# A change to a kernel

A Trainium2 kernel in raw Bass. Each change is traced through the code before it is run; then its result is given, and at the end why.

## The inputs

From the reference program:

~~~python
kernel_name = 'mk_cond_resid_d1_seqx_r2_6b83ad'
~~~

The reference program's inputs, by name, type and shape:

~~~text
x: float32 [16, 512, 512]
itok_BxS_0_999: int32 [16, 512]
itok_BxS_0_4: int32 [16, 512]
cond_512: float32 [16, 256]
cond_64: float32 [16, 64]
fside_Bx32_0: float32 [16, 32]
mask_BxS_ik0: int32 [16, 512]
L0_cond_pw_g: float32 [500, 512]
L0_cond_pw_b: float32 [500, 512]
L0_cond_cp_g: float32 [5, 512]
L0_cond_cp_b: float32 [5, 512]
L0_cond_tm_g: float32 [5, 512]
L0_cond_tm_b: float32 [5, 512]
L0_cond_ms_g: float32 [3, 512]
L0_cond_ms_b: float32 [3, 512]
L0_cond_mem_W1: float32 [256, 512]
L0_cond_mem_b1: float32 [512]
L0_cond_mem_W2: float32 [512, 512]
L0_cond_mem_b2: float32 [512]
L0_cond_mem_g: float32 [512]
L0_cond_mem_be: float32 [512]
L0_cond_noi_W1: float32 [64, 512]
L0_cond_noi_b1: float32 [512]
L0_cond_noi_W2: float32 [512, 512]
L0_cond_noi_b2: float32 [512]
L0_cond_noi_g: float32 [512]
L0_cond_noi_be: float32 [512]
L0_cond_res_W1: float32 [32, 512]
L0_cond_res_b1: float32 [512]
L0_cond_res_W2: float32 [512, 512]
L0_cond_res_b2: float32 [512]
L0_cond_res_g: float32 [512]
L0_cond_res_be: float32 [512]
L0_cond_int_W1: float32 [3072, 512]
L0_cond_int_b1: float32 [512]
L0_cond_int_W2: float32 [512, 512]
L0_cond_int_b2: float32 [512]
L0_cond_int_g: float32 [512]
L0_cond_int_be: float32 [512]
L0_cond_aw: float32 [6]
~~~

## The kernel

This version passes the check below. Parts that the changes do not touch are left out, as marked.

~~~python
from contextlib import ExitStack
import numpy as np
import concourse.bass as bass
from concourse import mybir
from concourse.alu_op_type import AluOpType as ALU
BATCHES, TOKENS, D = 16, 512, 512
P = 128
TT = TOKENS // P
FT = D // P
KT = 4 * FT
AHEAD = 3
RING = 4
STAGE = 6
EPS = 1e-5
NETS = 3
CLS_HI, CLS_LO, SCL_HI, SCL_LO = 0, 32, 64, 96
ORDER = [("x", f) for f in range(FT)]
for _f in range(FT):
    ORDER += [("t", _f), ("s", _f)]
ORDER += [("h", f) for f in range(FT)]
MOD_BEFORE = [sum(kind != "x" for kind, _ in ORDER[:k]) for k in range(KT + 1)]
TR_BEFORE = [sum(kind != "s" for kind, _ in ORDER[:k]) for k in range(KT + 1)]
NORM_BEFORE = [sum(kind in "th" for kind, _ in ORDER[:k]) for k in range(KT + 1)]
MODS, TRS, NORMS = MOD_BEFORE[KT], TR_BEFORE[KT], NORM_BEFORE[KT]
SECOND_AT = {3: 0, 5: 1, 7: 2, 9: 3}
LAST_DONE = [FT * (KT - RING) + n for n in (2 * RING - 1, 2 * RING, 3 * RING, 4 * RING)]
PREP_AT = {4: (7, 8, 9), 5: (10, 11), 6: (12, 13), 7: (14, 15)}
PREP2_AT = {9: (0, 1), 10: (2, 3)}
CLASS_SUM_AT = {2: (0,), 3: (1,), 4: (5,), 5: (6, 7, 8), 6: (9, 10, 11)}
HIDDEN_AT, CLASS_TURN_AT, CLASS_AT = 4, 7, 9
NETS_AT, NETS_TURN_AT, TURN_AT, BIAS_AT = (6, 7, 8), 9, 11, (13, 14, 15)
Y_MUL_AT = {False: (0, 2, 4, 6), True: (4, 5, 6, 7)}
Y_STATS_AT = {False: (1, 3, 5, 7), True: (4, 5, 6, 7)}
Y_NORM_AT = {False: (2, 4, 6, 8), True: (5, 6, 7, 8)}
PAD_COLS = ((0, 5, (CLS_HI, CLS_LO)), (5, 3, (SCL_HI, SCL_LO)))
NB = NETS * BATCHES
def build(nc, x, ids, pid, small, small_at, scales, rows, net_vecs, pw, W1s, W2s, int_W1, int_W2, out):
    f32, f32r, i32 = mybir.dt.float32, mybir.dt.float32r, mybir.dt.int32
    ACT = mybir.ActivationFunctionType
    AX = mybir.AxisListType
    x_v = x.rearrange("b (p t) d -> b p t d", t=TT)
    out_v = out.rearrange("b (p t) d -> b p t d", t=TT)
    with ExitStack() as ctx:
        def sb(name, shape, dt=f32):
            return ctx.enter_context(nc.sbuf_tensor(name, shape, dt))
        def sem(name):
            return ctx.enter_context(nc.semaphore(name))
        x_sb = sb("x_sb", [P, TT, D])
        xhat = sb("xhat", [P, TT, D])
        y_sb = sb("y_sb", [P, TT, D])
        pw_rows = sb("pw_rows", [P, TT, 2 * D])
        xbe = sb("xbe", [P, 2, TT, D])
        xT = sb("xT", [P, 2, TOKENS])
        v_sb = sb("v_sb", [P, 2, TOKENS])
        cat_hi = sb("cat_hi", [P, RING, TOKENS], f32r)
        cat_lo = sb("cat_lo", [P, RING, TOKENS], f32r)
        z_sb = sb("z_sb", [P, FT, TOKENS])
        with ExitStack() as prologue:
            def scratch(name, shape):
                return prologue.enter_context(nc.sbuf_tensor(name, shape, f32))
            net_rows = scratch("net_rows", [NB, 3, D])
            net_h = scratch("net_h", [NB, D])
            net_hidT = scratch("net_hidT", [P, NETS * FT, BATCHES])
            net_outT = scratch("net_outT", [P, FT, NB])
            mT = scratch("mT", [P, FT, NB])
            class_cols = scratch("class_cols", [P, FT, P])
        hid_hi = sb("hid_hi", [P, FT, TOKENS], f32r)
        hid_lo = sb("hid_lo", [P, FT, TOKENS], f32r)
        w1_hi = sb("w1_hi", [P, KT, D], f32r)
# ... lines 70 to 86 left out
        xst = sb("xst", [P, TT, 6])
        xmv = sb("xmv", [P, TT, 2])
        xve = sb("xve", [P, TT])
        xrs = sb("xrs", [P, TT])
        yst = sb("yst", [P, TT, 6])
        ymv = sb("ymv", [P, TT, 2])
        yve = sb("yve", [P, TT])
# ... lines 94 to 101 left out
        def part(name, *dims):
            at, n = small_at[name]
            v = small_sb[:, at:at + n]
            return v.rearrange("p (a b) -> p a b", b=dims[0]) if dims else v
# ... lines 106 to 110 left out
        hid_ps = ctx.enter_context(nc.psum_tensor("hid_ps", [P, FT, D], f32))
        t_ps = ctx.enter_context(nc.psum_tensor("t_ps", [P, TOKENS], f32))
        g_ps = ctx.enter_context(nc.psum_tensor("g_ps", [P, TOKENS], f32))
        o_ps = ctx.enter_context(nc.psum_tensor("o_ps", [P, 2, D], f32))
# ... lines 115 to 155 left out
        xaggr = sem("xaggr")
        xve_done = sem("xve_done")
        xrs_done = sem("xrs_done")
        xhat_done = sem("xhat_done")
        ymul = sem("ymul")
        yadd = sem("yadd")
        ystat = sem("ystat")
# ... lines 163 to 165 left out
        yhat_done = sem("yhat_done")
# ... lines 167 to 174 left out
        tr_ready = sem("tr_ready")
        t_copied = sem("t_copied")
        x_hi_done = sem("x_hi_done")
        x_lo_done = sem("x_lo_done")
        picked = sem("picked")
        v_done = sem("v_done")
# ... lines 181 to 185 left out
        hid_lo_done = sem("hid_lo_done")
        second_done = sem("second_done")
        stored = [sem(f"stored{p}") for p in range(2)]
        last_stored = sem("last_stored")
        last_lo_done = sem("last_lo_done")
        def wait(eng, s, value):
            if not isinstance(value, int) or value > 0:
                eng.wait_ge(s, value)
        tiles = []
        def add(tensor, row, rows=P):
            tiles.append((tensor[row:row + rows, :], rows))
            return len(tiles) - 1
        SOURCE = {"h": 0, "t": 1, "s": 5}
# ... lines 199 to 201 left out
        MOD = []
        NET = []
        for i, (kind, f) in enumerate(ORDER[FT:]):
# ... lines 205 to 219 left out
        PE_TILES = [n for n in range(NETS * FT, len(tiles)) if not W2_0 <= n < BIAS0]
        ACT_TILES = MOD + list(range(W2_0, BIAS0))
        def used(order, n):
            return order.index(n) + 1
        def stage_wait(eng, n):
            eng.wait_ge(stage_in[n % STAGE], 16 * (n // STAGE + 1))
        def released(eng, n):
            if n in PE_TILES:
                eng.wait_ge(pe_used, used(PE_TILES, n))
            if n in ACT_TILES:
                eng.wait_ge(act_used, used(ACT_TILES, n))
            if n < NETS * FT and n % NETS:
                eng.wait_ge(dve_used, n - n // NETS)
            if n < NETS * FT and n % NETS == 0:
                eng.wait_ge(act_began, n // NETS + 1)
        block = ctx.enter_context(nc.Block())
        @block.sync
        def _(sp):
            def load_x(b):
                wait(sp, tr_ready, TRS * (b - 1) + FT)
                wait(sp, xhat_done, TT * b)
                wait(sp, xbe_done, TT * b)
                sp.dma_start(x_sb[:, :, :], x_v[b]).then_inc(x_in, 16)
            def load_ids(b):
                wait(sp, onehot_ready, b)
                for half in range(2):
                    sp.dma_start(ids_sb[64 * half:64 * half + 64, :],
                                 ids[half, b].partition_broadcast(64)).then_inc(ids_in, 16)
            def store(b, par):
                sp.wait_ge(out_ready, TT * (b + 1))
                sp.dma_start(out_v[b], xbe[:, par]).then_inc(stored[par], 16)
            sp.dma_start(small_sb[:, :], small).then_inc(small_in, 16)
            for n, (src, rows_in_tile) in enumerate(tiles):
                if n == NETS:
                    sp.dma_start(x_sb[:, :, :], x_v[0]).then_inc(x_in, 16)
                if n == NETS * (FT - 1):
                    load_ids(0)
                    sp.dma_start(tab_raw, scales).then_inc(table_in, 16)
                    sp.dma_start(pid_all[:, :], pid).then_inc(pid_in, 16)
                if n == NETS * FT + 2:
                    sp.dma_start(rows_bc[:, :, :], rows.partition_broadcast(P)).then_inc(rows_bc_in, 16)
                if n == NETW2:
                    sp.dma_start(net_rows[:, :, :], net_vecs).then_inc(net_rows_in, 16)
                if n == NETW2 + 6:
                    load_x(1)
                    load_ids(1)
                if n >= STAGE:
                    released(sp, n - STAGE)
                sp.dma_start(stage[n % STAGE][0:rows_in_tile, :], src).then_inc(stage_in[n % STAGE], 16)
            def chunk(b, par, first=False, last=False):
                if not (first or last):
                    load_x(b + 1)
                    load_ids(b + 1)
                if not first:
                    store(b - 1, 1 - par)
            chunk(0, 0, first=True)
            with sp.Fori(0, BATCHES // 2 - 1) as pair:
                b = 2 * pair + 1
                chunk(b, 1)
                chunk(b + 1, 0)
            chunk(BATCHES - 1, 1, last=True)
            for t in range(TT):
                sp.wait_ge(out_ready, TT * (BATCHES - 1) + t + 1)
                sp.dma_start(out_v[BATCHES - 1, :, t, :], xbe[:, 1, t, :]).then_inc(last_stored, 16)
            sp.wait_ge(last_stored, 16 * TT)
            for par in range(2):
                sp.wait_ge(stored[par], 16 * (BATCHES // 2 - par))
        @block.gpsimd
        def _(pool):
            def rstd(stat_sem, count, ve, ve_sem, rs, rs_sem, mv, cols, nth):
                pool.wait_ge(stat_sem, count)
                pool.tensor_tensor(ve[:, cols], mv[:, cols, 1], eps_col[:, cols], ALU.add).then_inc(ve_sem, 1)
                pool.wait_ge(ve_sem, nth)
                pool.tensor_tensor(rs[:, cols], ve[:, cols], minus_half[:, cols], ALU.pow).then_inc(rs_sem, 1)
            def x_rstd(b):
                wait(pool, xhat_done, TT * b)
                rstd(xaggr, TT * (b + 1), xve, xve_done, xrs, xrs_done, xmv, slice(0, TT), b + 1)
            def add_be(b, par):
                wait(pool, stored[par], 8 * (b - par))
                wait(pool, x_in, 16 * (b + 1))
                for t in range(TT):
                    pool.tensor_tensor(xbe[:, par, t, :], x_sb[:, t, :], be_bc, ALU.add).then_inc(xbe_done, 1)
            def pid_copy(b):
                for t in range(TT):
                    wait(pool, rows_in[t], 16 * b)
                pool.tensor_copy(pid_now[:, :], pid_all[:, bass.ds(b * TT, TT)]).then_inc(pid_ready, 1)
                pool.wait_ge(pid_ready, b + 1)
            def gather(b, t):
                wait(pool, yadd, TT * (b - 1) + t + 1)
                pool.nop(nofuse=True)
                pool.indirect_dma_start(pw_rows[:, t, :], None, pw[:, :],
                                        bass.IndirectOffsetOnAxis(ap=pid_now[:, t:t + 1], axis=0)
                                        ).then_inc(rows_in[t], 16)
            def low_part(b, kk):
                n = MODS * b + MOD_BEFORE[kk]
                if ORDER[kk][0] == "x":
                    return
                pool.wait_ge(m_hi_done, n + 1)
                pool.tensor_tensor(cat_lo[:, kk % RING, :], v_sb[:, MOD_BEFORE[kk] % 2, :],
                                   cat_hi[:, kk % RING, :].bitcast(f32), ALU.subtract).then_inc(m_lo_done, 1)
            def hidden_low(b, h):
                pool.wait_ge(hid_hi_done, FT * b + h + 1)
                pool.tensor_tensor(hid_lo[:, h, :], z_sb[:, h, :], hid_hi[:, h, :].bitcast(f32),
                                   ALU.subtract).then_inc(hid_lo_done, 1)
            pool.memset(minus_half[:, :], -0.5).then_inc(half_ready, 1)
            pool.memset(eps_col[:, :], EPS).then_inc(half_ready, 1)
            pool.wait_ge(half_ready, 2)
            pool.memset(nrs[:, :], 0.0).then_inc(hid_lo_done, FT)
            pool.memset(class_cols[:, :, :], 0.0).then_inc(cols_cleared, 1)
            def sum_low(i):
                pool.wait_ge(w_hi_done, i + 1)
                pool.tensor_tensor(w1_lo[:, i, :], z_sb[:, i % 2, :], w1_hi[:, i, :].bitcast(f32),
                                   ALU.subtract).then_inc(sum_lo_done, 1)
            for i in range(FT - 1):
                sum_low(i)
            x_rstd(0)
            sum_low(FT - 1)
            pool.wait_ge(tab_hi_done, 1)
            pool.wait_ge(sum_lo_done, FT)
            for i, base in enumerate((CLS_LO, SCL_LO, CLS_LO)):
                rows = slice(base, base + 32)
                wait(pool, tables_ready, i)
                pool.tensor_tensor(class_tab[rows, i, :], tab_raw[rows, i, :],
                                   class_tab[rows, i, :].bitcast(f32), ALU.subtract).then_inc(tables_ready, 1)
            pool.wait_ge(tables_ready, 3)
            pool.wait_ge(pid_in, 16)
# ... lines 346 to 350 left out
            def net_rstd():
                pool.wait_ge(net_stats, 1)
                pool.tensor_tensor(nrs[0:NB, 0:1], nmv[0:NB, 1:2], eps_col[0:NB, 0:1], ALU.add).then_inc(net_ve, 1)
                pool.wait_ge(net_ve, 1)
                pool.tensor_tensor(nrs[0:NB, 1:2], nrs[0:NB, 0:1], minus_half[0:NB, 0:1], ALU.pow).then_inc(net_rs, 1)
            def chunk(b, par, first=False, last=False):
                for k in range(KT):
                    kk = k + AHEAD
                    if first and kk < FT + AHEAD:
                        continue
                    if first and k == NETS_TURN_AT + 1:
                        net_rstd()
                    if kk < KT:
                        low_part(b, kk)
                    elif not last:
                        low_part(b + 1, kk - KT)
                    if not first and k < 2:
                        hidden_low(b - 1, 2 * k)
                        hidden_low(b - 1, 2 * k + 1)
                    if k in Y_STATS_AT[first]:
                        t = Y_STATS_AT[first].index(k)
                        rstd(yaggr, TT * b + t + 1, yve, yve_done, yrs, yrs_done, ymv, slice(t, t + 1), TT * b + t + 1)
                    if not first and k in (4, 6, 8, 10):
                        t = (k - 4) // 2
                        rstd(faggr, TT * (b - 1) + t + 1, fve, fve_done, frs, frs_done, fmv, slice(t, t + 1),
                             TT * (b - 1) + t + 1)
                    if not last:
                        if k == 8:
                            pid_copy(b + 1)
                        if k in (8, 9, 10, 11):
                            gather(b + 1, k - 8)
                        if k == 12:
                            x_rstd(b + 1)
                        if k == (15 if first else 14):
                            if first:
                                pool.wait_ge(act_used, MODS + FT)
                                pool.wait_ge(pe_used, len(PE_TILES))
                            add_be(b + 1, 1 - par)
                    if first and k == FT:
                        pool.wait_ge(rows_bc_in, 16)
                        add_be(0, 0)
# ... lines 392 to 402 left out
        def _(act):
# ... lines 404 to 406 left out
            def begin_sum(i):
                n = NETS * i
                stage_wait(act, n)
                wait(act, sum_lo_done, i - 1)
                act.activation(z_sb[:, i % 2, :], stage[n % STAGE], ACT.Copy, scale=w_mix[:, 2:3]).then_inc(act_began, 1)
            def prepare(i, dst, n, scale):
# ... lines 413 to 415 left out
                else:
# ... lines 417 to 422 left out
                    act.wait_ge(act_used, i - FT + 1)
                act.activation(dst, slot, ACT.Copy).then_inc(w_hi_done, 1)
            def prepare_w1(i):
                if i < FT:
                    prepare(i, w1_hi[:, i, :], None, None)
                else:
                    j = SOURCE[ORDER[i][0]]
                    prepare(i, w1_hi[:, i, :], MOD[i - FT], w_mix[:, j:j + 1])
            def prepare_w2(k):
                prepare(KT + k, w2_hi[:, k, :], W2_0 + k, 1.0)
            def nets_silu():
                act.wait_ge(pe_used, used(PE_TILES, NET[-1]))
                for i in range(NETS * FT):
                    act.activation(net_hidT[:, i, :], o_ps[:, 0, i * BATCHES:(i + 1) * BATCHES],
                                   ACT.Silu, bias=b1_cols[:, i:i + 1]).then_inc(net_silu, 1)
            def nets_copy():
                act.wait_ge(pe_used, used(PE_TILES, NETW2 + NETS * FT - 1))
                act.activation(net_outT[:, :, :].rearrange("p k b -> p (k b)"), o_ps[:, 0, 0:FT * NB],
                               ACT.Copy).then_inc(net_copied, 1)
            def make(b, kk):
                kind, f = ORDER[kk]
                if kind == "x":
                    act.wait_ge(tr_ready, TRS * b + TR_BEFORE[kk] + 1)
                    wait(act, first_done, FT * (KT * b + kk - RING + 1))
                    act.activation(cat_hi[:, kk % RING, :], t_ps[:, :], ACT.Copy).then_inc(x_hi_done, 1)
                    return
                if kind in "th":
                    act.wait_ge(tr_ready, TRS * b + TR_BEFORE[kk] + 1)
                    wait(act, v_done, MODS * b + MOD_BEFORE[kk] - (1 if (kind == "h") == (f > 0) and not (kind == "t" and f > 0) else 2))
                    act.activation(xT[:, NORM_BEFORE[kk] % 2, :], t_ps[:, :], ACT.Copy).then_inc(t_copied, 1)
                act.wait_ge(v_done, MODS * b + MOD_BEFORE[kk] + 1)
                wait(act, first_done, FT * (KT * b + kk - RING + 1))
                act.activation(cat_hi[:, kk % RING, :], v_sb[:, MOD_BEFORE[kk] % 2, :], ACT.Copy).then_inc(m_hi_done, 1)
            def hidden(b, h, tail=False):
                done = LAST_DONE[h] if tail else FT * (KT - 1) + h + 1
                act.wait_ge(first_done, FT * KT * b + done)
                act.wait_ge(hid_lo_done, FT * b + h + 1)
                act.activation(z_sb[:, h, :], hid_ps[:, h, :], ACT.Silu,
                               bias=batch_bias[:, h, bass.ds(b, 1)]).then_inc(z_done, 1)
            def hidden_high(b, h):
                act.wait_ge(z_done, FT * b + h + 1)
                act.wait_ge(second_done, TT * (b + 1))
                act.activation(hid_hi[:, h, :], z_sb[:, h, :], ACT.Copy).then_inc(hid_hi_done, 1)
            begin_sum(0)
            prepare_w1(0)
            begin_sum(1)
            make(0, 0)
            for kk in range(1, FT):
                if kk + 1 < FT:
                    begin_sum(kk + 1)
                else:
                    act.wait_ge(table_in, 16)
                    act.activation(class_tab[:, :, :], tab_raw, ACT.Copy).then_inc(tab_hi_done, 1)
                make(0, kk)
                prepare_w1(kk)
# ... lines 478 to 480 left out
            def chunk(b, first=False, last=False):
                for k in range(KT):
                    if first:
                        if k + AHEAD < FT + AHEAD:
                            continue
                        for i in PREP_AT.get(k, ()):
                            prepare_w1(i)
                        for i in PREP2_AT.get(k, ()):
                            prepare_w2(i)
                        if k == HIDDEN_AT + 1:
                            nets_silu()
                        if k == NETS_AT[-1] + 1:
                            nets_copy()
                    if not first and k == 0:
                        for h in range(FT):
                            hidden(b - 1, h)
                    kk = k + AHEAD
                    if kk < KT:
                        make(b, kk)
                    elif not last:
                        make(b + 1, kk - KT)
                    if not first and k < 2:
                        hidden_high(b - 1, 2 * k)
                        hidden_high(b - 1, 2 * k + 1)
# ... lines 505 to 514 left out
        def _(dve):
            def x_stats(b, t):
                if t == 0:
                    dve.wait_ge(x_in, 16 * (b + 1))
                dve.bn_stats(xst[:, t, :], x_sb[:, t, :]).then_inc(xstat, 1)
                dve.wait_ge(xstat, TT * b + t + 1)
                dve.nop(nofuse=True)
                dve.bn_aggr(xmv[:, t, :], xst[:, t, :]).then_inc(xaggr, 1)
            def x_norm(b, t):
                dve.wait_ge(xrs_done, b + 1)
                if t == 0:
                    wait(dve, tr_ready, TRS * (b - 1) + TR_BEFORE[KT - FT])
                    wait(dve, ymul, TT * b)
                dve.tensor_scalar(xhat[:, t, :], x_sb[:, t, :], xmv[:, t, 0:1], xrs[:, t:t + 1],
                                  ALU.subtract, ALU.mult).then_inc(xhat_done, 1)
            def y_mul(b, t):
                dve.wait_ge(rows_in[t], 16 * (b + 1))
                dve.wait_ge(xhat_done, TT * (b + 1))
                wait(dve, tr_ready, TRS * b)
                if isinstance(b, int) and b == 0 and t == 0:
                    dve.wait_ge(tables_ready, 3)
                dve.tensor_tensor(y_sb[:, t, :], xhat[:, t, :], pw_rows[:, t, 0:D], ALU.mult).then_inc(ymul, 1)
            def y_add(b, t):
                n = TT * b + t + 1
                dve.wait_ge(ymul, n)
                dve.tensor_tensor(y_sb[:, t, :], y_sb[:, t, :], pw_rows[:, t, D:2 * D], ALU.add).then_inc(yadd, 1)
                dve.wait_ge(yadd, n)
                dve.bn_stats(yst[:, t, :], y_sb[:, t, :]).then_inc(ystat, 1)
                dve.wait_ge(ystat, n)
                dve.nop(nofuse=True)
                dve.bn_aggr(ymv[:, t, :], yst[:, t, :]).then_inc(yaggr, 1)
            def y_norm(b, t):
                dve.wait_ge(yrs_done, TT * b + t + 1)
                dve.tensor_scalar(y_sb[:, t, :], y_sb[:, t, :], ymv[:, t, 0:1], yrs[:, t:t + 1],
                                  ALU.subtract, ALU.mult).then_inc(yhat_done, 1)
            def compare(b):
                dve.wait_ge(ids_in, 32 * (b + 1))
                wait(dve, picked, MODS * b)
                dve.tensor_scalar(onehot[:, :], ids_sb[:, :], cls_val[:, 0:1], None, ALU.is_equal).then_inc(onehot_ready, 1)
            def make(b, kk):
                kind, f = ORDER[kk]
                if kind == "x":
                    dve.wait_ge(x_hi_done, FT * b + f + 1)
                    dve.tensor_tensor(cat_lo[:, kk % RING, :], t_ps[:, :], cat_hi[:, kk % RING, :].bitcast(f32),
                                      ALU.subtract).then_inc(x_lo_done, 1)
                    return
                n = MODS * b + MOD_BEFORE[kk]
                dve.wait_ge(t_copied, NORMS * b + NORM_BEFORE[kk] + (kind != "s"))
                dve.wait_ge(picked, n + 1)
                wait(dve, m_lo_done, n - 1)
                slot = (NORM_BEFORE[kk] - (kind == "s")) % 2
                dve.tensor_tensor(v_sb[:, MOD_BEFORE[kk] % 2, :], g_ps[:, :], xT[:, slot, :], ALU.mult).then_inc(v_done, 1)
            def out_stats(b, t):
                n = TT * b + t + 1
                dve.wait_ge(second_done, n + TT)
                wait(dve, out_ready, n - 1)
                dve.tensor_tensor(o_sb[:, :], o_ps[:, t % 2, :], b2_bc, ALU.add).then_inc(o_done, 1)
                dve.wait_ge(o_done, n + 1)
                dve.bn_stats(fst[:, t, :], o_sb[:, :]).then_inc(fstat, 1)
                dve.wait_ge(fstat, n)
                dve.nop(nofuse=True)
                dve.bn_aggr(fmv[:, t, :], fst[:, t, :]).then_inc(faggr, 1)
                dve.wait_ge(faggr, n)
                dve.scalar_tensor_tensor(o_sb[:, :], o_sb[:, :], fmv[:, t, 0:1], g_bc,
                                         ALU.subtract, ALU.mult).then_inc(fnum, 1)
            def out_sum(b, t, par):
                n = TT * b + t + 1
                dve.wait_ge(fnum, n)
                dve.wait_ge(frs_done, n)
                dve.wait_ge(xbe_done, n)
                dve.scalar_tensor_tensor(xbe[:, par, t, :], o_sb[:, :], frs[:, t:t + 1], xbe[:, par, t, :],
                                         ALU.mult, ALU.add).then_inc(out_ready, 1)
            def hidden_parts(b, h):
                dve.wait_ge(z_done, FT * b + h + 1)
                dve.wait_ge(second_done, TT * (b + 1))
                dve.tensor_copy(hid_hi[:, h, :], z_sb[:, h, :]).then_inc(hid_hi_done, 1)
                dve.wait_ge(hid_hi_done, FT * b + h + 1)
                dve.tensor_tensor(hid_lo[:, h, :], z_sb[:, h, :], hid_hi[:, h, :].bitcast(f32),
                                  ALU.subtract).then_inc(last_lo_done, 1)
            def link(ins):
                links[0] += 1
                ins.then_inc(dve_chain, 1)
                dve.wait_ge(dve_chain, links[0])
# ... lines 598 to 606 left out
            def prepare(i, dst_hi, dst_lo):
                v = z_sb[:, i % 2, :]
                dve.wait_ge(w_hi_done, i + 1)
                dve.tensor_tensor(dst_lo, v, dst_hi.bitcast(f32), ALU.subtract).then_inc(w_lo_done, 1)
            def prepare_w1(i):
                prepare(i, w1_hi[:, i, :], w1_lo[:, i, :])
            def prepare_w2(k):
                prepare(KT + k, w2_hi[:, k, :], w2_lo[:, k, :])
            def class_pad():
                dve.wait_ge(pe_used, used(PE_TILES, MOD[-1]))
                dve.wait_ge(cols_cleared, 1)
                sums = o_ps[:, 1, 0:FT * 8].rearrange("p (k c) -> p k c", c=8)
                for at, n_cls, bases in PAD_COLS:
                    for base in bases:
                        dve.tensor_copy(class_cols[:, :, base:base + n_cls], sums[:, :, at:at + n_cls]).then_inc(cols_ready, 1)
            def class_rows():
                dve.wait_ge(class_turned, 1)
                link(dve.tensor_copy(class_bias[:, :], o_ps[:, 1, :]))
                for base in (CLS_LO, SCL_LO):
                    rows = slice(base, base + 32)
                    dve.tensor_tensor(class_bias[rows, :], o_ps[rows, 1, :], class_bias[rows, :].bitcast(f32),
                                      ALU.subtract).then_inc(class_bias_ready, 1)
            def nets_stats():
                dve.wait_ge(net_as_rows, 1)
                dve.wait_ge(net_rows_in, 16)
                link(dve.tensor_tensor(net_h[:, :], o_ps[0:NB, 1, :], net_rows[:, 0, :], ALU.add))
                link(dve.bn_stats(nst[0:NB, :], net_h[:, :]))
                dve.bn_aggr(nmv[0:NB, :], nst[0:NB, :]).then_inc(net_stats, 1)
            def nets_norm():
                dve.wait_ge(net_rs, 1)
                link(dve.tensor_scalar(net_h[:, :], net_h[:, :], nmv[0:NB, 0:1], nrs[0:NB, 1:2],
                                       ALU.subtract, ALU.mult))
                link(dve.tensor_tensor(net_h[:, :], net_h[:, :], net_rows[:, 1, :], ALU.mult))
                dve.tensor_tensor(net_h[:, :], net_h[:, :], net_rows[:, 2, :], ALU.add).then_inc(m_rows, 1)
            def nets_weigh():
                dve.wait_ge(net_turned, 1)
                turned = o_ps[:, 0, 0:FT * NB].rearrange("p (k q) -> p k q", q=NB)
                for n in range(NETS):
                    cols = slice(BATCHES * n, BATCHES * (n + 1))
                    dve.tensor_scalar(mT[:, :, cols], turned[:, :, cols], w_mix[:, 2 + n:3 + n], None,
                                      ALU.mult).then_inc(mT_ready, 1)
            def add_b1():
                dve.wait_ge(pe_used, len(PE_TILES))
                for h in range(FT):
                    dve.tensor_scalar(batch_bias[:, h, :], o_ps[:, 1, h * BATCHES:(h + 1) * BATCHES],
                                      ib1_cols[:, h:h + 1], None, ALU.add).then_inc(batch_bias_ready, 1)
            links = [0]
            dve.wait_ge(small_in, 16)
            link(dve.reduce_max(w_tmp[:, 1:2], w_mix, AX.X))
            dve.tensor_scalar(w_tmp[:, 0:1], w_tmp[:, 1:2], -1.0, None, ALU.mult).then_inc(mix_max, 1)
            dve.wait_ge(mix_exp, 1)
            link(dve.reduce_sum(w_tmp[:, 2:3], w_mix, AX.X))
            link(dve.reciprocal(w_tmp[:, 3:4], w_tmp[:, 2:3]))
            dve.tensor_scalar(w_mix, w_mix, w_tmp[:, 3:4], None, ALU.mult).then_inc(mix_ready, 1)
            dve.wait_ge(mix_ready, 1)
            for i, j in enumerate((1, 5, 0)):
                dve.tensor_scalar(shifts[:, FT * i:FT * (i + 1), :], shifts[:, FT * i:FT * (i + 1), :],
                                  w_mix[:, j:j + 1], None, ALU.mult).then_inc(shifts_ready, 1)
            for kk in range(FT):
                sum_blocks(kk)
# ... lines 667 to 669 left out
                        x_stats(0, t)
            dve.memset(w_tmp[:, 0:1], 0.0).then_inc(o_done, 1)
            compare(0)
            for t in range(TT):
                x_norm(0, t)
            for kk in range(FT, FT + AHEAD):
                make(0, kk)
                prepare_w1(kk)
            def chunk(b, par, first=False, last=False):
                for k in range(KT):
                    kk = k + AHEAD
                    if first:
                        if kk < FT + AHEAD:
                            continue
                        for j in PREP_AT.get(k, ()):
                            prepare_w1(j)
                        for j in PREP2_AT.get(k, ()):
                            prepare_w2(j)
                        if k == CLASS_TURN_AT:
                            class_pad()
                        if k == CLASS_TURN_AT + 1:
                            class_rows()
                        if k == NETS_TURN_AT + 1:
                            nets_stats()
                        if k == TURN_AT:
                            nets_norm()
                        if k == TURN_AT + 1:
                            nets_weigh()
                    if kk < KT:
                        make(b, kk)
                    elif not last:
                        make(b + 1, kk - KT)
                    if k in Y_NORM_AT[first]:
                        y_norm(b, Y_NORM_AT[first].index(k))
                    if k in Y_MUL_AT[first]:
                        y_mul(b, Y_MUL_AT[first].index(k))
                    if k in Y_STATS_AT[first]:
                        y_add(b, Y_STATS_AT[first].index(k))
                    if not first and k in (4, 6, 8, 10):
                        out_stats(b - 1, (k - 4) // 2)
                    if not first and k in (5, 7, 9, 11):
                        out_sum(b - 1, (k - 5) // 2, 1 - par)
                    if not last:
                        if k in (8, 9, 10, 11):
                            x_stats(b + 1, k - 8)
                        if k == 13:
                            compare(b + 1)
                        if k in (14, 15):
                            x_norm(b + 1, 2 * (k - 14))
                            x_norm(b + 1, 2 * (k - 14) + 1)
                if first:
                    add_b1()
            chunk(0, 0, first=True)
# ... lines 723 to 733 left out
        def _(pe):
            def shared_bank(out_at, lhsT, rhs, first_of_bank, last):
                for h in range(FT):
                    ins = pe.matmul(out_at(h), lhsT[:, h * P:(h + 1) * P], rhs,
                                    start=(first_of_bank and h == 0), stop=last, skip_group_check=True)
                return ins
            def class_sum(i):
                kind, f = ORDER[FT + i]
                at, n_cls = (5, 3) if kind == "s" else (0, 5)
                pe.wait_ge(shifts_ready, 3)
                stage_wait(pe, MOD[i])
                shared_bank(lambda h: o_ps[:, 1, 8 * h + at:8 * h + at + n_cls], stage[MOD[i] % STAGE],
                            shifts[:, FT * "tsh".index(kind) + f, 0:n_cls], i == 0,
                            i == MODS - 1).then_inc(pe_used, 1)
            def class_turn():
                pe.wait_ge(cols_ready, 4)
                for h in range(FT):
                    ins = pe.transpose(o_ps[:, 1, h * P:(h + 1) * P], class_cols[:, h, :], ident)
                ins.then_inc(class_turned, 1)
# ... lines 753 to 775 left out
            def nets_to_rows():
                pe.wait_ge(net_copied, 1)
                pe.wait_ge(class_bias_ready, 2)
                for k in range(FT):
                    ins = pe.transpose(o_ps[0:NB, 1, k * P:(k + 1) * P], net_outT[:, k, :], ident)
                ins.then_inc(net_as_rows, 1)
            def nets_turn():
                pe.wait_ge(m_rows, 1)
                for k in range(FT):
                    ins = pe.transpose(o_ps[:, 0, k * NB:(k + 1) * NB], net_h[:, k * P:(k + 1) * P], ident[0:NB, 0:NB])
                ins.then_inc(net_turned, 1)
# ... lines 787 to 794 left out
                                i == NETS * FT - 1).then_inc(pe_used, 1)
            def make(b, kk):
                kind, f = ORDER[kk]
                if kind != "s":
                    if kind == "x" and f > 0:
                        pe.wait_ge(x_lo_done, FT * b + f)
                    elif kind == "t" and f == 0:
                        pe.wait_ge(x_lo_done, FT * (b + 1))
                    else:
                        wait(pe, t_copied, NORMS * b + NORM_BEFORE[kk])
                    if kind == "x":
                        pe.wait_ge(x_in, 16 * (b + 1))
                    elif f == 0:
                        pe.wait_ge(xhat_done if kind == "t" else yhat_done, TT * (b + 1))
                    src = {"x": x_sb, "t": xhat, "h": y_sb}[kind]
                    for t in range(TT):
                        ins = pe.transpose(t_ps[:, t * P:(t + 1) * P], src[:, t, f * P:(f + 1) * P], ident)
                    ins.then_inc(tr_ready, 1)
                if kind != "x":
                    wait(pe, v_done, MODS * b + MOD_BEFORE[kk])
                    pe.wait_ge(onehot_ready, b + 1)
                    if isinstance(b, int):
                        pe.wait_ge(tables_ready, 3)
                    pe.matmul(g_ps[:, :], class_tab[:, "tsh".index(kind), f * P:(f + 1) * P], onehot[:, :],
                              start=True, stop=True).then_inc(picked, 1)
            def first_ready(b, k, bias_last=False):
                if bias_last and k < FT:
                    pe.wait_ge(sum_lo_done, k + 1)
                elif bias_last:
                    pe.wait_ge(w_lo_done, k + 1 - FT)
                if k < FT:
                    pe.wait_ge(x_lo_done, FT * b + k + 1)
                else:
                    pe.wait_ge(m_lo_done, MODS * b + MOD_BEFORE[k] + 1)
            def first_part(k, h, start):
                hi, lo = cat_hi[:, k % RING, :], cat_lo[:, k % RING, :]
                cols = slice(h * P, (h + 1) * P)
                acc = hid_ps[:, h, :]
                pe.matmul(acc, w1_hi[:, k, cols], hi, start=start, stop=False)
                pe.matmul(acc, w1_hi[:, k, cols], lo, start=False, stop=False)
                pe.matmul(acc, w1_lo[:, k, cols], hi, start=False, stop=(k == KT - 1)).then_inc(first_done, 1)
# ... lines 836 to 846 left out
            def second(b, t):
                pe.wait_ge(hid_lo_done, FT * (b + 2))
                pe.wait_ge(o_done, TT * b + t)
                for k in range(FT):
                    ins = second_part(o_ps[:, t % 2, :], t, k)
                ins.then_inc(second_done, 1)
            def second_part(acc, t, k):
                cols = slice(t * P, (t + 1) * P)
                pe.matmul(acc, hid_hi[:, k, cols], w2_hi[:, k, :], start=(k == 0), stop=False)
                pe.matmul(acc, hid_lo[:, k, cols], w2_hi[:, k, :], start=False, stop=False)
                return pe.matmul(acc, hid_hi[:, k, cols], w2_lo[:, k, :], start=False, stop=(k == FT - 1))
# ... lines 858 to 872 left out
            def chunk(b, first_chunk=False, last=False):
                for k in range(KT):
                    kk = k + AHEAD
                    if first_chunk:
                        if k in BIAS_AT:
                            batch_sum(BIAS_AT.index(k))
                    if first_chunk and k < FT:
                        pass
                    elif kk < KT:
                        make(b, kk)
                    elif not last:
                        make(b + 1, kk - KT)
                    if first_chunk and k == NETS_TURN_AT:
                        nets_to_rows()
                    if last and k == KT - RING:
                        last_tiles(b)
                        return
                    first(b, k, bias_last=first_chunk)
                    if first_chunk:
                        if k + 2 < FT:
                            make(b, k + 2)
                        for i in CLASS_SUM_AT.get(k, ()):
                            class_sum(i)
                        if k == FT - 1:
                            for i in range(AHEAD):
                                make(b, FT + i)
                                class_sum(2 + i)
                        if k == HIDDEN_AT:
                            nets_hidden()
                        if k == CLASS_TURN_AT:
                            class_turn()
                        if k == TURN_AT:
                            nets_turn()
                        if k in NETS_AT:
                            nets_output(NETS_AT.index(k))
                    if not first_chunk and k in SECOND_AT:
                        second(b - 1, SECOND_AT[k])
                if first_chunk:
                    pe.wait_ge(w_lo_done, KT)
# ... lines 912 to 923 left out
_NETS = ["mem", "noi", "res"]
def kernel(**inputs):
# ... lines 926 to 929 left out
    def put(name, a):
        a = np.ascontiguousarray(a)
        arrays[name] = a
        return nc.dram_tensor(name, a.shape, mybir.dt.from_np(a.dtype), kind="ExternalInput").ap()
    def given(name):
        return np.asarray(inputs[name])
    def cond(name):
        return given("L0_cond_" + name)
    def by_column(ids):
        return ids.reshape(BATCHES, P, TT).transpose(0, 2, 1).reshape(BATCHES, TOKENS)
    def cols(v):
        return v.reshape(FT, P).T
    def turned(tab):
        t = tab.T.reshape(FT, P, -1).transpose(1, 0, 2)
        return np.pad(t, ((0, 0), (0, 0), (0, 5 - t.shape[2]))).reshape(P, -1)
    def features_first(v):
        t = v.T
        t = np.pad(t, ((0, -len(t) % P), (0, 0)))
        return t.reshape(-1, P, BATCHES).transpose(1, 0, 2).reshape(P, -1)
# ... lines 949 to 972 left out
    args = dict(
# ... lines 974 to 984 left out
        out=nc.dram_tensor("out", (BATCHES, TOKENS, D), mybir.dt.float32, kind="ExternalOutput").ap(),
# ... lines 986 to 990 left out
~~~

## The check

Each version is built for the chip and then run in the instruction-level simulator with its race detector on. The run must end, and the outputs must be finite and agree with the reference within bounds. A version can fail by a data race, a semaphore race, a deadlock, NaN or inf, wrong values, a read of memory that it has not written, or a refusal by the build. The simulator fills memory that was never written with NaN and refuses most reads of bytes that still belong to an earlier tile.

## Change 1, to the kernel above

~~~diff
--- before.py
+++ after.py
@@ -19,9 +19,8 @@
     ORDER += [("t", _f), ("s", _f)]
 ORDER += [("h", f) for f in range(FT)]
 MOD_BEFORE = [sum(kind != "x" for kind, _ in ORDER[:k]) for k in range(KT + 1)]
-TR_BEFORE = [sum(kind != "s" for kind, _ in ORDER[:k]) for k in range(KT + 1)]
-NORM_BEFORE = [sum(kind in "th" for kind, _ in ORDER[:k]) for k in range(KT + 1)]
-MODS, TRS, NORMS = MOD_BEFORE[KT], TR_BEFORE[KT], NORM_BEFORE[KT]
+TR_BEFORE = [sum(kind in "xh" for kind, _ in ORDER[:k]) for k in range(KT + 1)]
+MODS, TRS = MOD_BEFORE[KT], TR_BEFORE[KT]
 SECOND_AT = {3: 0, 5: 1, 7: 2, 9: 3}
 LAST_DONE = [FT * (KT - RING) + n for n in (2 * RING - 1, 2 * RING, 3 * RING, 4 * RING)]
 PREP_AT = {4: (7, 8, 9), 5: (10, 11), 6: (12, 13), 7: (14, 15)}
@@ -29,7 +28,8 @@
 CLASS_SUM_AT = {2: (0,), 3: (1,), 4: (5,), 5: (6, 7, 8), 6: (9, 10, 11)}
 HIDDEN_AT, CLASS_TURN_AT, CLASS_AT = 4, 7, 9
 NETS_AT, NETS_TURN_AT, TURN_AT, BIAS_AT = (6, 7, 8), 9, 11, (13, 14, 15)
-Y_MUL_AT = {False: (0, 2, 4, 6), True: (4, 5, 6, 7)}
+X_NORM_AT = {False: (0, 2, 4, 6), True: (4, 6)}
+Y_MUL_AT = {False: (0, 1, 2, 3), True: (4, 4, 5, 5)}
 Y_STATS_AT = {False: (1, 3, 5, 7), True: (4, 5, 6, 7)}
 Y_NORM_AT = {False: (2, 4, 6, 8), True: (5, 6, 7, 8)}
 PAD_COLS = ((0, 5, (CLS_HI, CLS_LO)), (5, 3, (SCL_HI, SCL_LO)))
@@ -40,17 +40,18 @@
     AX = mybir.AxisListType
     x_v = x.rearrange("b (p t) d -> b p t d", t=TT)
     out_v = out.rearrange("b (p t) d -> b p t d", t=TT)
+    stats_dram = nc.dram_tensor("token_stats", (P, 2 * TT), f32, kind="Internal").ap()
     with ExitStack() as ctx:
         def sb(name, shape, dt=f32):
             return ctx.enter_context(nc.sbuf_tensor(name, shape, dt))
         def sem(name):
             return ctx.enter_context(nc.semaphore(name))
         x_sb = sb("x_sb", [P, TT, D])
-        xhat = sb("xhat", [P, TT, D])
         y_sb = sb("y_sb", [P, TT, D])
         pw_rows = sb("pw_rows", [P, TT, 2 * D])
         xbe = sb("xbe", [P, 2, TT, D])
-        xT = sb("xT", [P, 2, TOKENS])
+        xhatT = sb("xhatT", [P, FT, TOKENS])
+        stats_bc = sb("stats_bc", [P, P, 2, TT])
         v_sb = sb("v_sb", [P, 2, TOKENS])
         cat_hi = sb("cat_hi", [P, RING, TOKENS], f32r)
         cat_lo = sb("cat_lo", [P, RING, TOKENS], f32r)
@@ -63,6 +64,7 @@
             net_hidT = scratch("net_hidT", [P, NETS * FT, BATCHES])
             net_outT = scratch("net_outT", [P, FT, NB])
             mT = scratch("mT", [P, FT, NB])
+            first_yT = scratch("first_yT", [P, TOKENS])
             class_cols = scratch("class_cols", [P, FT, P])
         hid_hi = sb("hid_hi", [P, FT, TOKENS], f32r)
         hid_lo = sb("hid_lo", [P, FT, TOKENS], f32r)
@@ -87,7 +89,8 @@
         xst = sb("xst", [P, TT, 6])
         xmv = sb("xmv", [P, TT, 2])
         xve = sb("xve", [P, TT])
-        xrs = sb("xrs", [P, TT])
+        x_pack = sb("x_pack", [P, 2, TT])
+        xrs = x_pack[:, 1, :]
         yst = sb("yst", [P, TT, 6])
         ymv = sb("ymv", [P, TT, 2])
         yve = sb("yve", [P, TT])
@@ -156,6 +159,10 @@
         xaggr = sem("xaggr")
         xve_done = sem("xve_done")
         xrs_done = sem("xrs_done")
+        x_packed = sem("x_packed")
+        stats_in = sem("stats_in")
+        x_kept = sem("x_kept")
+        centred = sem("centred")
         xhat_done = sem("xhat_done")
         ymul = sem("ymul")
         yadd = sem("yadd")
@@ -188,6 +195,8 @@
         stored = [sem(f"stored{p}") for p in range(2)]
         last_stored = sem("last_stored")
         last_lo_done = sem("last_lo_done")
+        def yT(b):
+            return first_yT[:, :] if isinstance(b, int) and b == 0 else z_sb[:, 0, :]
         def wait(eng, s, value):
             if not isinstance(value, int) or value > 0:
                 eng.wait_ge(s, value)
@@ -237,7 +246,7 @@
         def _(sp):
             def load_x(b):
                 wait(sp, tr_ready, TRS * (b - 1) + FT)
-                wait(sp, xhat_done, TT * b)
+                wait(sp, ymul, TT * b)
                 wait(sp, xbe_done, TT * b)
                 sp.dma_start(x_sb[:, :, :], x_v[b]).then_inc(x_in, 16)
             def load_ids(b):
@@ -292,8 +301,19 @@
                 pool.wait_ge(ve_sem, nth)
                 pool.tensor_tensor(rs[:, cols], ve[:, cols], minus_half[:, cols], ALU.pow).then_inc(rs_sem, 1)
             def x_rstd(b):
-                wait(pool, xhat_done, TT * b)
-                rstd(xaggr, TT * (b + 1), xve, xve_done, xrs, xrs_done, xmv, slice(0, TT), b + 1)
+                pool.wait_ge(xaggr, TT * (b + 1))
+                pool.nop(nofuse=True)
+                pool.tensor_copy(x_pack[:, 0, :], xmv[:, :, 0]).then_inc(xve_done, 1)
+                rstd(xaggr, TT * (b + 1), xve, xve_done, xrs, xrs_done, xmv, slice(0, TT), 2 * (b + 1))
+                pool.wait_ge(xrs_done, b + 1)
+                pool.nop(nofuse=True)
+                pool.dma_start(stats_dram, x_pack[:, :, :].rearrange("p s t -> p (s t)")).then_inc(x_packed, 16)
+            def x_spread(b):
+                wait(pool, xhat_done, FT * b)
+                pool.wait_ge(x_packed, 16 * (b + 1))
+                pool.nop(nofuse=True)
+                pool.dma_start(stats_bc[:, :, :, :].rearrange("q p s t -> q (p s t)"),
+                               stats_dram.rearrange("p c -> (p c)").partition_broadcast(P)).then_inc(stats_in, 16)
             def add_be(b, par):
                 wait(pool, stored[par], 8 * (b - par))
                 wait(pool, x_in, 16 * (b + 1))
@@ -334,6 +354,7 @@
                 sum_low(i)
             x_rstd(0)
             sum_low(FT - 1)
+            x_spread(0)
             pool.wait_ge(tab_hi_done, 1)
             pool.wait_ge(sum_lo_done, FT)
             for i, base in enumerate((CLS_LO, SCL_LO, CLS_LO)):
@@ -381,6 +402,8 @@
                             gather(b + 1, k - 8)
                         if k == 12:
                             x_rstd(b + 1)
+                        if k == 13:
+                            x_spread(b + 1)
                         if k == (15 if first else 14):
                             if first:
                                 pool.wait_ge(act_used, MODS + FT)
@@ -445,11 +468,15 @@
                     act.wait_ge(tr_ready, TRS * b + TR_BEFORE[kk] + 1)
                     wait(act, first_done, FT * (KT * b + kk - RING + 1))
                     act.activation(cat_hi[:, kk % RING, :], t_ps[:, :], ACT.Copy).then_inc(x_hi_done, 1)
+                    wait(act, v_done, MODS * (b - 1) + 2 * FT)
+                    act.activation(xhatT[:, f, :], t_ps[:, :], ACT.Copy).then_inc(x_kept, 1)
                     return
-                if kind in "th":
+                if kind == "h":
                     act.wait_ge(tr_ready, TRS * b + TR_BEFORE[kk] + 1)
-                    wait(act, v_done, MODS * b + MOD_BEFORE[kk] - (1 if (kind == "h") == (f > 0) and not (kind == "t" and f > 0) else 2))
-                    act.activation(xT[:, NORM_BEFORE[kk] % 2, :], t_ps[:, :], ACT.Copy).then_inc(t_copied, 1)
+                    wait(act, v_done, MODS * b + MOD_BEFORE[kk])
+                    if f == 0:
+                        act.wait_ge(hid_lo_done, FT * (b + 1))
+                    act.activation(yT(b), t_ps[:, :], ACT.Copy).then_inc(t_copied, 1)
                 act.wait_ge(v_done, MODS * b + MOD_BEFORE[kk] + 1)
                 wait(act, first_done, FT * (KT * b + kk - RING + 1))
                 act.activation(cat_hi[:, kk % RING, :], v_sb[:, MOD_BEFORE[kk] % 2, :], ACT.Copy).then_inc(m_hi_done, 1)
@@ -520,24 +547,27 @@
                 dve.wait_ge(xstat, TT * b + t + 1)
                 dve.nop(nofuse=True)
                 dve.bn_aggr(xmv[:, t, :], xst[:, t, :]).then_inc(xaggr, 1)
-            def x_norm(b, t):
-                dve.wait_ge(xrs_done, b + 1)
-                if t == 0:
-                    wait(dve, tr_ready, TRS * (b - 1) + TR_BEFORE[KT - FT])
-                    wait(dve, ymul, TT * b)
-                dve.tensor_scalar(xhat[:, t, :], x_sb[:, t, :], xmv[:, t, 0:1], xrs[:, t:t + 1],
-                                  ALU.subtract, ALU.mult).then_inc(xhat_done, 1)
+            def x_norm(b, f):
+                dve.wait_ge(x_kept, FT * b + f + 1)
+                dve.wait_ge(stats_in, 16 * (b + 1))
+                mean, deviation = [stats_bc[:, :, i, :].rearrange("q p t -> q t p") for i in range(2)]
+                v = xhatT[:, f, :].rearrange("q (t p) -> q t p", t=TT)
+                dve.tensor_tensor(v, v, mean, ALU.subtract).then_inc(centred, 1)
+                dve.wait_ge(centred, FT * b + f + 1)
+                dve.tensor_tensor(v, v, deviation, ALU.mult).then_inc(xhat_done, 1)
             def y_mul(b, t):
                 dve.wait_ge(rows_in[t], 16 * (b + 1))
-                dve.wait_ge(xhat_done, TT * (b + 1))
+                dve.wait_ge(xrs_done, b + 1)
                 wait(dve, tr_ready, TRS * b)
                 if isinstance(b, int) and b == 0 and t == 0:
                     dve.wait_ge(tables_ready, 3)
-                dve.tensor_tensor(y_sb[:, t, :], xhat[:, t, :], pw_rows[:, t, 0:D], ALU.mult).then_inc(ymul, 1)
+                dve.scalar_tensor_tensor(y_sb[:, t, :], x_sb[:, t, :], xmv[:, t, 0:1], pw_rows[:, t, 0:D],
+                                         ALU.subtract, ALU.mult).then_inc(ymul, 1)
             def y_add(b, t):
                 n = TT * b + t + 1
                 dve.wait_ge(ymul, n)
-                dve.tensor_tensor(y_sb[:, t, :], y_sb[:, t, :], pw_rows[:, t, D:2 * D], ALU.add).then_inc(yadd, 1)
+                dve.scalar_tensor_tensor(y_sb[:, t, :], y_sb[:, t, :], xrs[:, t:t + 1], pw_rows[:, t, D:2 * D],
+                                         ALU.mult, ALU.add).then_inc(yadd, 1)
                 dve.wait_ge(yadd, n)
                 dve.bn_stats(yst[:, t, :], y_sb[:, t, :]).then_inc(ystat, 1)
                 dve.wait_ge(ystat, n)
@@ -555,15 +585,19 @@
                 kind, f = ORDER[kk]
                 if kind == "x":
                     dve.wait_ge(x_hi_done, FT * b + f + 1)
-                    dve.tensor_tensor(cat_lo[:, kk % RING, :], t_ps[:, :], cat_hi[:, kk % RING, :].bitcast(f32),
+                    dve.wait_ge(x_kept, FT * b + f + 1)
+                    dve.tensor_tensor(cat_lo[:, kk % RING, :], xhatT[:, f, :], cat_hi[:, kk % RING, :].bitcast(f32),
                                       ALU.subtract).then_inc(x_lo_done, 1)
                     return
                 n = MODS * b + MOD_BEFORE[kk]
-                dve.wait_ge(t_copied, NORMS * b + NORM_BEFORE[kk] + (kind != "s"))
+                if kind == "h":
+                    dve.wait_ge(t_copied, FT * b + f + 1)
+                else:
+                    dve.wait_ge(xhat_done, FT * b + f + 1)
                 dve.wait_ge(picked, n + 1)
                 wait(dve, m_lo_done, n - 1)
-                slot = (NORM_BEFORE[kk] - (kind == "s")) % 2
-                dve.tensor_tensor(v_sb[:, MOD_BEFORE[kk] % 2, :], g_ps[:, :], xT[:, slot, :], ALU.mult).then_inc(v_done, 1)
+                dve.tensor_tensor(v_sb[:, MOD_BEFORE[kk] % 2, :], g_ps[:, :],
+                                  yT(b) if kind == "h" else xhatT[:, f, :], ALU.mult).then_inc(v_done, 1)
             def out_stats(b, t):
                 n = TT * b + t + 1
                 dve.wait_ge(second_done, n + TT)
@@ -670,9 +704,9 @@
                         x_stats(0, t)
             dve.memset(w_tmp[:, 0:1], 0.0).then_inc(o_done, 1)
             compare(0)
-            for t in range(TT):
-                x_norm(0, t)
             for kk in range(FT, FT + AHEAD):
+                if ORDER[kk][0] == "t":
+                    x_norm(0, ORDER[kk][1])
                 make(0, kk)
                 prepare_w1(kk)
             def chunk(b, par, first=False, last=False):
@@ -699,10 +733,13 @@
                         make(b, kk)
                     elif not last:
                         make(b + 1, kk - KT)
+                    if k in X_NORM_AT[first]:
+                        x_norm(b, X_NORM_AT[first].index(k) + (FT - len(X_NORM_AT[first])))
                     if k in Y_NORM_AT[first]:
                         y_norm(b, Y_NORM_AT[first].index(k))
-                    if k in Y_MUL_AT[first]:
-                        y_mul(b, Y_MUL_AT[first].index(k))
+                    for t in range(TT):
+                        if Y_MUL_AT[first][t] == k:
+                            y_mul(b, t)
                     if k in Y_STATS_AT[first]:
                         y_add(b, Y_STATS_AT[first].index(k))
                     if not first and k in (4, 6, 8, 10):
@@ -714,9 +751,6 @@
                             x_stats(b + 1, k - 8)
                         if k == 13:
                             compare(b + 1)
-                        if k in (14, 15):
-                            x_norm(b + 1, 2 * (k - 14))
-                            x_norm(b + 1, 2 * (k - 14) + 1)
                 if first:
                     add_b1()
             chunk(0, 0, first=True)
@@ -795,18 +829,18 @@
                                 i == NETS * FT - 1).then_inc(pe_used, 1)
             def make(b, kk):
                 kind, f = ORDER[kk]
-                if kind != "s":
+                if kind in "xh":
                     if kind == "x" and f > 0:
-                        pe.wait_ge(x_lo_done, FT * b + f)
-                    elif kind == "t" and f == 0:
-                        pe.wait_ge(x_lo_done, FT * (b + 1))
+                        pe.wait_ge(x_kept, FT * b + f)
+                    elif kind == "h" and f == 0:
+                        pe.wait_ge(x_kept, FT * (b + 1))
                     else:
-                        wait(pe, t_copied, NORMS * b + NORM_BEFORE[kk])
+                        wait(pe, t_copied, FT * b + f)
                     if kind == "x":
                         pe.wait_ge(x_in, 16 * (b + 1))
                     elif f == 0:
-                        pe.wait_ge(xhat_done if kind == "t" else yhat_done, TT * (b + 1))
-                    src = {"x": x_sb, "t": xhat, "h": y_sb}[kind]
+                        pe.wait_ge(yhat_done, TT * (b + 1))
+                    src = x_sb if kind == "x" else y_sb
                     for t in range(TT):
                         ins = pe.transpose(t_ps[:, t * P:(t + 1) * P], src[:, t, f * P:(f + 1) * P], ident)
                     ins.then_inc(tr_ready, 1)
~~~

### Trace

1. The hunks in order.
- Constants: TR_BEFORE now counts x and h. NORM_BEFORE and NORMS go. X_NORM_AT is new and Y_MUL_AT changes.
- Buffers: `xhat` (8 KiB) and `xT` (4 KiB) go. `xhatT` (8 KiB), `stats_bc` (128·2·4·4 = 4 KiB), DRAM `token_stats`, scratch `first_yT` (2 KiB) and `x_pack` (32 B, holding `xrs`) come.
- Semaphores x_packed, stats_in, x_kept, centred; helper `yT`.
- SP: load_x waits ymul, not xhat_done.
- Pool: x_rstd packs mean and rstd and stores them; x_spread broadcasts them.
- ACT: x tiles are also copied to xhatT; h copies go to yT.
- DVE: x_norm works on transposed tiles; y_mul and y_add use x_sb, xmv and xrs; make reads xhatT or yT; schedules move.
- PE: transposes for x and h only, with new t_ps waits.

2. Space. Persistent change is -12 KiB + 12 KiB + 16 B, so a full sum is not needed. Scratch order: net_rows 0–6144, net_h to 8192, three of 768 to 10496, first_yT to 12544, class_cols to 14592. hid_hi and hid_lo take 16384 B after the prologue closes, so scratch stays under them. first_yT lies under hid_lo[1] and hid_lo[2].

3. Can hidden_low(0,1) overwrite first_yT while DVE reads it? Pool waits hid_hi_done; ACT's hid_hi waits z_done; z waits `FT * KT * b + done` = 61 or more. That first_done needs first_ready for k=15, m_lo_done 12, hence v_done 12. All first_yT reads are over.

4. yT for b≥1 is z_sb[:,0]. Readers of z(b-1): ACT hid_hi and Pool hid_lo. ACT waits `hid_lo_done, FT * (b + 1)`. The nrs memset gives 4 and hidden_low of 0..b-1 gives 4b, total 4(b+1), so all are finished. For b=0 the value 4 comes from the memset. The next hidden(b,0) needs the h=0 accumulation through k=15, hence v of h3; the unseen last_tiles order cannot finish h=0 without k=15. The prologue's weight use of z_sb meets only b=0, which uses first_yT. Single buffering between h tiles: `v_done, MODS*b + MOD_BEFORE[kk]` covers the prior read.

5. Counts. TRS = 8, MODS = 12. ACT waits for x_f: 8b+f+1; for h_f: 8b+4+f+1. PE increments in that order. load_x(b) waits 8(b-1)+4, the x transposes of b-1. y_mul(b) waits 8b, all h transposes of b-1, before y_sb is overwritten. t_copied is now 4 per batch: PE waits 4b+f, DVE 4b+f+1. These agree.

6. t_ps. PE before x_f (f>0) waits x_kept 4b+f; x0 waits t_copied 4b; h0 waits x_kept 4(b+1). ACT reads t_ps twice, cat_hi then xhatT, and only the second is awaited by PE. Is the first covered? The Trainium skill's PSUM page calls the ScalarE queue strict FIFO, so the second's completion follows the first's read. DVE no longer reads t_ps: cat_lo uses xhatT after `x_kept`. It also waits x_hi_done, so cat_hi is ready.

7. xhatT reuse. ACT for batch b waits `MODS * (b - 1) + 2 * FT`: b=0 gives -4, skipped; b=1 gives 8; b=15 gives 176. Eight v products are t0,s0..t3,s3 of b-1, the last readers of xhatT. DVE's own subtract and multiply precede those. cat_lo of x_f reads raw xhatT before x_norm(f): x0 to x2 in the previous chunk, x3 at k=0, x_norm(3) at k=6.

8. x_norm schedule. Later chunks: f=0..3 at k=0,2,4,6; t0..t3 are made at k=1,3,5,7. First chunk: f=0,1 before kk=4 and kk=6 in the prologue; index+2 gives f=2 at k=4, f=3 at k=6, while t2 is made at k=5 and t3 at k=7. xhat_done thus rises in f order, and the product waits 4b+f+1.

9. Statistics. Pool copies the mean (xve_done 2b+1), adds eps (2b+2), waits 2(b+1), then pow gives xrs_done b+1, waited before the DMA. Both halves of x_pack are complete. x_spread waits x_packed 16(b+1), so the DRAM bytes have landed. Layout: flat p·8+s·4+t; mean view is q t p with steps 1 and 8; v is column t·128+p, exactly the transpose's token order. All 1024 elements are written on 128 partitions.

10. Can the next store to token_stats overtake the previous broadcast read? x_rstd(b+1) waits xaggr 4(b+2), incremented by DVE in x_stats(b+1) after x_norm(b), which waited stats_in 16(b+1). Ordered. stats_bc overwrite waits xhat_done 4b, all users of batch b-1. x_pack's previous DMA was waited by x_spread; xrs readers y_add(b) precede x_stats(b+1) on DVE and each is waited through yadd. The xmv overwrite follows y_mul on DVE; Pool's reads of xmv are covered by stats_in.

11. y path. (x-mean)·w, then ·rstd + bias, equals the old value. y_mul waits xrs_done, which follows xaggr, so xmv is complete; x_in was waited in x_stats. First chunk: y_mul 0,1 at k=4 and 2,3 at k=5; y_add 0 at 4, 1 at 5, and y_norm(0) at 5. Later: muls at 0..3, adds at 1,3,5,7. Order holds. The gather waits yadd, after both reads of pw_rows.

12. x_sb reuse: readers are x transposes, x_stats, add_be, y_mul. load_x waits tr_ready, xbe_done, ymul; x_stats precedes y_mul on DVE. Covered.

13. Does load_x(1) inside the tile loop now hang? It waits ymul 4, DVE k=5. It stands at n=NETW2+6. Tile order is partly left out, but PE use order (class_sum 0–5, nets_hidden, class_sum 6–11, nets_output) and the in-order use counts point to all MOD and NET tiles before NETW2. y_mul at k=5 needs w1 through i=11, i.e. MOD[7], PE make(0,8) after nets_hidden, and the row gathers: none needs tiles after NETW2+5. x_stats(1) at k=8 comes after k=5. No cycle appears.

14. Steady state: load_x(b+1) needs ymul from k=3 of chunk b, x_stats comes at k=8. Pool x_spread(b+1) at k=13 needs x_norm through k=6. DVE x_norm(b) at k=0 needs stats from the previous chunk's k=13. ACT's wait at h0 needs hidden_low from k<2. No cycle here.

15. Operands. DVE tensor_tensor reads two SBUF inputs, both from partition 0, so the different-quadrant hazard does not arise. `xrs[:, t:t + 1]` is a [P,1] scalar. Pool touches SBUF only; the DMAs do not cast. Removed names (xhat, xT, NORMS) do not occur in printed remaining code; the left-out lines are unseen.

16. Weighing. No fault was found. The riskiest new accesses are z_sb[:,0] as yT, closed by `act.wait_ge(hid_lo_done, FT * (b + 1))`, and load_x(1)'s wait on ymul, closed by Y_MUL_AT True ending at k=5. The remaining doubt is the unseen tile order and the FIFO-based double read of t_ps. The forecast is a pass.

Verdict before the run: it passes the check (chance of passing: 85 in 100).

### Result

The version passed the check.

## Why change 1 passed

A near version failed with a data race:

~~~text
PsumBankConflict: PSUM bank conflict (core 0): DVE READ(t_ps) and the earlier Activation READ(t_ps) both use PSUM bank 4, partitions 0-31, and nothing orders them: the earlier instruction is Activation instruction #6 and engine DVE is only synchronized with Activation instructions through #5.
Prior Instruction I-865 : ACT Activation out=[dt.float32@xhatT_set:[[2048, 128], [1, 512]]] in=[dt.float32@t_ps_set:[[512, 128], [1, 512]], 0, 1, 0] func=ActivationFunctionType.Copy  update:S[x_kept]++1
[cut]
~~~

From that version to this one:

~~~diff
--- before.py
+++ after.py
@@ -586,5 +586,6 @@
                 if kind == "x":
                     dve.wait_ge(x_hi_done, FT * b + f + 1)
-                    dve.tensor_tensor(cat_lo[:, kk % RING, :], t_ps[:, :], cat_hi[:, kk % RING, :].bitcast(f32),
+                    dve.wait_ge(x_kept, FT * b + f + 1)
+                    dve.tensor_tensor(cat_lo[:, kk % RING, :], xhatT[:, f, :], cat_hi[:, kk % RING, :].bitcast(f32),
                                       ALU.subtract).then_inc(x_lo_done, 1)
                     return
@@ -831,8 +832,6 @@
                 if kind in "xh":
                     if kind == "x" and f > 0:
-                        pe.wait_ge(x_lo_done, FT * b + f)
                         pe.wait_ge(x_kept, FT * b + f)
                     elif kind == "h" and f == 0:
-                        pe.wait_ge(x_lo_done, FT * (b + 1))
                         pe.wait_ge(x_kept, FT * (b + 1))
                     else:
~~~

The near version broke at `t_ps`. In the earlier kernel ACT copied each x tile out of `t_ps`, and DVE read the bank only after `x_hi_done`, when no further ACT read of it followed. The change adds a second ACT read, `act.activation(xhatT[:, f, :], t_ps[:, :], ACT.Copy).then_inc(x_kept, 1)`, after that increment.

The near version kept DVE's `cat_lo` read of `t_ps` behind `x_hi_done` alone. Its message names exactly that pair: the DVE read against Activation instruction #6, the `xhatT` copy that updates `x_kept`, with DVE synchronized only through #5. Both are reads of bank 4, partitions 0-31. The deciding rule is in the message, and the Trainium skill's PSUM page agrees: two engines on one bank and quadrant collide, reads against reads included.

The passing version waits `dve.wait_ge(x_kept, FT * b + f + 1)` and reads `xhatT[:, f, :]`, so DVE leaves the bank altogether and finds the copy finished. Only ACT then reads `t_ps`, so PE needs only `x_kept` before the next transpose. That is why the `x_lo_done` waits could go. ACT's two reads are in strict FIFO order, and `x_kept` follows the second. From batch 1 on, where `yT` is `z_sb[:, 0, :]`, its overwrite is held behind the last readers of the previous batch's `z_sb` by `act.wait_ge(hid_lo_done, FT * (b + 1))`; batch 0 uses `first_yT`.

On a chip. No chip run of this version is shown, and a pass in the simulator leaves that open.

The trace in hindsight. The forecast was right. Step 6 decided it: it noted that "DVE no longer reads t_ps", that `cat_lo` waits `x_kept`, and that PE is covered by the second ACT read. It did not spell out that a DVE read beside ACT's second read would collide. Recounted: `TRS` 8, `MODS` 12, the `xhatT` wait 8 at b=1 and 176 at b=15, `hid_lo_done` 4(b+1). Step 13 inferred the tile order from use counts, and step 4 relied on the unseen `last_tiles` for the final batch. The pass settles, for the simulator, both of these, the double read of `t_ps` and the unseen uses of removed names.

To carry over. To carry over: when a second engine read of a PSUM tile is added after the semaphore that releases another engine's read, check that the two engines' reads are ordered or that the other engine takes its data from SBUF, since two engines' reads of one bank and quadrant with nothing to order them also collide.
